# A change to a kernel

A Trainium2 kernel in Tile. Each change is traced through the code before it is run; then its result is given, and at the end why.

## The inputs

From the reference program:

~~~python
kernel_name = 'mk_seq_postln_d1_jaxref_r4_b56138'
_drawn_inputs = setup_inputs
def setup_inputs(seed: int=0):
    np.random.seed(seed)
    _w = jnp.asarray
    def _L0_attn_setup():
        import jax, jax.numpy as jnp
        import numpy as np
        import math
        D_MODEL = 512
        NUM_HEADS = 16
        HEAD_DIM = D_MODEL // NUM_HEADS
        key = jax.random.key(seed)
        k_x, k_wqkv, k_bqkv, k_wo, k_bo = jax.random.split(key, 5)
        B, S = (2, 512)
        scale = 1.0 / math.sqrt(D_MODEL)
        return {'x': jax.random.normal(k_x, (B, S, D_MODEL), dtype=jnp.float32), 'w_qkv': jax.random.normal(k_wqkv, (3 * D_MODEL, D_MODEL), dtype=jnp.float32) * scale, 'b_qkv': jax.random.normal(k_bqkv, (3 * D_MODEL,), dtype=jnp.float32) * 0.01, 'w_out': jax.random.normal(k_wo, (D_MODEL, D_MODEL), dtype=jnp.float32) * scale, 'b_out': jax.random.normal(k_bo, (D_MODEL,), dtype=jnp.float32) * 0.01}
    _L0_attn_in = _L0_attn_setup()
    def _L0_ffn_setup():
        import jax, jax.numpy as jnp
        import numpy as np
        ZERO_POINT = 128.0
        def _dequant(wq, scale):
            return (wq.astype(jnp.float32) - ZERO_POINT) * scale[:, None]
        key = jax.random.key(seed)
        ks = jax.random.split(key, 7)
        H, I = (512, 2048)
        B, S = (2, 512)
        hidden_state = jax.random.normal(ks[0], (B, S, H), dtype=jnp.float32)
        gate_w = jax.random.randint(ks[1], (I, H), 0, 64, dtype=jnp.int32)
        up_w = jax.random.randint(ks[2], (I, H), 0, 64, dtype=jnp.int32)
        down_w = jax.random.randint(ks[3], (H, I), 0, 64, dtype=jnp.int32)
        gate_scale = jax.random.uniform(ks[4], (I,), dtype=jnp.float32) * 0.02
        up_scale = jax.random.uniform(ks[5], (I,), dtype=jnp.float32) * 0.02
        down_scale = jax.random.uniform(ks[6], (H,), dtype=jnp.float32) * 0.02
        return {'hidden_state': hidden_state, 'gate_w': gate_w, 'gate_scale': gate_scale, 'up_w': up_w, 'up_scale': up_scale, 'down_w': down_w, 'down_scale': down_scale}
    _L0_ffn_in = _L0_ffn_setup()
    _d = {'L0_attn_x': _L0_attn_in['x'], 'L0_attn_w_qkv': _L0_attn_in['w_qkv'], 'L0_attn_b_qkv': _L0_attn_in['b_qkv'], 'L0_attn_w_out': _L0_attn_in['w_out'], 'L0_attn_b_out': _L0_attn_in['b_out'], 'L0_ffn_gate_w': _L0_ffn_in['gate_w'], 'L0_ffn_gate_scale': _L0_ffn_in['gate_scale'], 'L0_ffn_up_w': _L0_ffn_in['up_w'], 'L0_ffn_up_scale': _L0_ffn_in['up_scale'], 'L0_ffn_down_w': _L0_ffn_in['down_w'], 'L0_ffn_down_scale': _L0_ffn_in['down_scale']}
    _x0 = _d['L0_attn_x']
    _d['L0_attn_x'] = jax.random.normal(jax.random.fold_in(jax.random.key(seed), 1), (4, 512, 512), dtype=_x0.dtype)
    del _x0
    return _d
def setup_inputs(seed=0):
    import zlib
    import numpy as np
    out = dict(_drawn_inputs(seed))
    spreads = {}
    factors = {}
    for name, (base, spread) in spreads.items():
        noise = np.random.default_rng([zlib.crc32(name.encode()), seed]).standard_normal(out[name].shape)
        drawn = base * np.exp(spread * noise) if base else spread * noise
        out[name] = jnp.asarray(drawn.astype(out[name].dtype))
    for name, factor in factors.items():
        out[name] = (out[name] * factor).astype(out[name].dtype)
    return out
~~~

## The kernel

This version passes the check below.

~~~python
import math
from contextlib import ExitStack
import concourse.bass as bass
import concourse.tile as tile
from concourse import mybir
from concourse.bass import ts
from concourse.masks import make_identity
from concourse._compat import with_exitstack
F32 = mybir.dt.float32
I32 = mybir.dt.int32
AF = mybir.ActivationFunctionType
ALU = mybir.AluOpType
AX = mybir.AxisListType
PSUM = bass.MemoryType.PSUM
EPS = 1e-5
ZERO_POINT = 128.0
MASKED = -3.0e38
@with_exitstack
def tile_attention_ffn_postln(
    ctx: ExitStack,
    tc: tile.TileContext,
    x: bass.AP,
    xT: bass.AP,
    w_qkvT: bass.AP,
    b_qk: bass.AP,
    b_v: bass.AP,
    w_outT: bass.AP,
    b_out: bass.AP,
    gate_wT: bass.AP,
    gate_s: bass.AP,
    up_wT: bass.AP,
    up_s: bass.AP,
    down_wT: bass.AP,
    down_s: bass.AP,
    out: bass.AP,
):
    nc = tc.nc
    P = 128
    B, D, S = xT.shape
    FF = gate_wT.shape[1]
    HD = 32
    NDC = D // P
    NFC = FF // P
    NT = S // P
    QSCALE = 1.0 / math.sqrt(HD)
    const = ctx.enter_context(tc.tile_pool(name="const", bufs=1))
    small = ctx.enter_context(tc.tile_pool(name="small", bufs=4))
    ps2 = ctx.enter_context(tc.tile_pool(name="ps2", bufs=2, space=PSUM))
    pst = ctx.enter_context(tc.tile_pool(name="pst", bufs=2, space=PSUM))
    psa = ctx.enter_context(tc.tile_pool(name="psa", bufs=2, space=PSUM))
    ident = const.tile([P, P], F32, name="ident")
    make_identity(nc, ident)
    mask = const.tile([P, 2, P], F32, name="mask")
    nc.gpsimd.memset(mask, 0.0)
    nc.gpsimd.affine_select(
        out=mask, in_=mask, compare_op=ALU.is_ge, fill=MASKED, base=0,
        pattern=[[0, 2], [-1, P]], channel_multiplier=1,
    )
    eps = const.tile([P, NT], F32, name="eps")
    nc.gpsimd.memset(eps, EPS)
    neghalf = const.tile([P, NT], F32, name="neghalf")
    nc.gpsimd.memset(neghalf, -0.5)
    p1 = tc.tile_pool(name="p1", bufs=2)
    w1 = p1.__enter__()
    def load_xT(b):
        t = w1.tile([P, NDC, S], F32, tag="xT", name=f"xT_{b}", bufs=1)
        nc.sync.dma_start(t, xT[b].rearrange("(c p) s -> p c s", p=P))
        return t
    w_a = const.tile([P, 4 * NDC * D], F32, tag="shared", name="w_attn")
    wqkv = w_a[:, : 3 * NDC * D].rearrange("p (t c e) -> p t c e", t=3, c=NDC)
    wo = w_a[:, 3 * NDC * D :].rearrange("p (c e) -> p c e", c=NDC)
    def load_wqkv(t):
        nc.scalar.dma_start(
            wqkv[:, t], w_qkvT[:, t * D : (t + 1) * D].rearrange("(c p) e -> p c e", p=P)
        )
    xT_now = load_xT(0)
    load_wqkv(0)
    bqk_sb = const.tile([P, 2 * NDC], F32, name="bqk_sb")
    nc.sync.dma_start(bqk_sb, b_qk)
    load_wqkv(1)
    load_wqkv(2)
    bv_sb = const.tile([P, D], F32, name="bv_sb")
    nc.sync.dma_start(bv_sb, b_v.partition_broadcast(P))
    bo_sb = const.tile([P, D], F32, name="bo_sb")
    nc.sync.dma_start(bo_sb, b_out.partition_broadcast(P))
    nc.scalar.dma_start(wo, w_outT.rearrange("(c p) e -> p c e", p=P))
    X = []
    for i in range(B * NT):
        t = const.tile([P, D], F32, tag=f"X{i}", name=f"X{i}")
        nc.sync.dma_start(t, x[ts(i, P), :])
        nc.gpsimd.tensor_tensor(t, t, bo_sb, ALU.add)
        X.append(t)
    gs_sb = const.tile([P, NFC], F32, name="gs_sb")
    nc.sync.dma_start(gs_sb, gate_s)
    us_sb = const.tile([P, NFC], F32, name="us_sb")
    nc.sync.dma_start(us_sb, up_s)
    ds_sb = const.tile([P, D], F32, name="ds_sb")
    nc.sync.dma_start(ds_sb, down_s.partition_broadcast(P))
    wgu = {}
    for name, src in (("g", gate_wT), ("u", up_wT)):
        for c in range(NDC):
            w = const.tile([P, FF], F32, tag=f"w{name}{c}", name=f"w{name}{c}")
            nc.sync.dma_start(w.bitcast(I32), src[ts(c, P), :])
            nc.vector.tensor_scalar(w, w.bitcast(I32), -ZERO_POINT, None, ALU.add)
            wgu[name, c] = w
    q_sb, k_sb, v_sb = {}, {}, {}
    def qk_unit(b, hg, src):
        ps = ps2.tile([P, 2, S], F32, tag="ps2", name=f"qk_{b}_{hg}")
        for t in range(2):
            for c in range(NDC):
                nc.tensor.matmul(
                    ps[:, t, :], wqkv[:, t, c, ts(hg, P)], src[:, c, :],
                    start=(c == 0), stop=(c == NDC - 1),
                )
        q = w1.tile([P, S], F32, tag="qk", name=f"q_{b}_{hg}", bufs=8)
        k = w1.tile([P, S], F32, tag="qk", name=f"k_{b}_{hg}", bufs=8)
        nc.vector.tensor_scalar(
            q, ps[:, 0, :], bqk_sb[:, hg : hg + 1], QSCALE, ALU.add, ALU.mult
        )
        nc.scalar.activation(
            k, ps[:, 1, :], AF.Identity, bias=bqk_sb[:, NDC + hg : NDC + hg + 1]
        )
        q_sb[b, hg], k_sb[b, hg] = q, k
    def v_unit(b, half, src):
        ps = ps2.tile([P, 2, D], F32, tag="ps2", name=f"v_{b}_{half}")
        for j in range(2):
            tt = 2 * half + j
            for c in range(NDC):
                nc.tensor.matmul(
                    ps[:, j, :], src[:, c, ts(tt, P)], wqkv[:, 2, c, :],
                    start=(c == 0), stop=(c == NDC - 1),
                )
            v = w1.tile([P, D], F32, tag="v", name=f"v_{b}_{tt}", bufs=8)
            nc.vector.tensor_tensor(v, ps[:, j, :], bv_sb, ALU.add)
            v_sb[b, tt] = v
    p_sb, pT_sb, av_ps, oT_sb = {}, {}, {}, {}
    def softmax_step(b, hp, qt):
        hg, r0 = hp // 2, (hp % 2) * 2 * HD
        n = (qt + 1) * P
        q, k = q_sb[b, hg], k_sb[b, hg]
        sc = ps2.tile([P, 2, S], F32, tag="ps2", name=f"sc_{b}_{hp}_{qt}")
        for j in range(2):
            r = slice(r0 + j * HD, r0 + (j + 1) * HD)
            nc.tensor.matmul(sc[:, j, :n], q[r, ts(qt, P)], k[r, :n], start=True, stop=True)
        nc.vector.tensor_tensor(sc[:, :, ts(qt, P)], sc[:, :, ts(qt, P)], mask, ALU.add)
        nmax = small.tile([P, 2], F32, tag="nmax", name=f"nmax_{b}_{hp}_{qt}")
        nc.vector.tensor_reduce(nmax, sc[:, :, :n], AX.X, ALU.max, negate=True)
        p = w1.tile([P, 2, S], F32, tag="p", name=f"p_{b}_{hp}_{qt}", bufs=3)
        tot = small.tile([P, 2], F32, tag="tot", name=f"tot_{b}_{hp}_{qt}")
        for j in range(2):
            nc.scalar.activation(
                p[:, j, :n], sc[:, j, :n], AF.Exp,
                bias=nmax[:, j : j + 1], accum_out=tot[:, j : j + 1],
            )
        rtot = small.tile([P, 2], F32, tag="rtot", name=f"rtot_{b}_{hp}_{qt}")
        nc.vector.reciprocal(rtot, tot)
        for j in range(2):
            nc.gpsimd.tensor_scalar(
                p[:, j, :n], p[:, j, :n], rtot[:, j : j + 1], 1.0, ALU.mult, ALU.mult
            )
        p_sb[b, hp, qt] = p
    def transpose_step(b, hp, qt):
        p = p_sb.pop((b, hp, qt))
        n = (qt + 1) * P
        pT = w1.tile([P, 2, S], F32, tag="pT", name=f"pT_{b}_{hp}_{qt}", bufs=2)
        for j in range(2):
            tp = pst.tile([P, S], F32, tag="tp", name=f"tp_{b}_{hp}_{qt}_{j}")
            for kc in range(qt + 1):
                nc.tensor.transpose(tp[:, ts(kc, P)], p[:, j, ts(kc, P)], ident)
            if j == 0:
                nc.vector.tensor_copy(pT[:, j, :n], tp[:, :n])
            else:
                nc.scalar.copy(pT[:, j, :n], tp[:, :n])
        pT_sb[b, hp, qt] = pT
    def av_step(b, hp, qt):
        pT = pT_sb.pop((b, hp, qt))
        hg = hp // 2
        if (b, hg) not in av_ps:
            av_ps[b, hg] = psa.tile([P, S], F32, tag="psa", name=f"av_{b}_{hg}")
        av = av_ps[b, hg]
        for kc in range(qt + 1):
            for j in range(2):
                h = 2 * hp + j
                r = (h % 4) * HD
                nc.tensor.matmul(
                    av[r : r + HD, ts(qt, P)], v_sb[b, kc][:, ts(h, HD)],
                    pT[:, j, ts(kc, P)], start=(kc == 0), stop=(kc == qt),
                )
        if hp % 2 == 1 and qt == NT - 1:
            oT = w1.tile([P, S], F32, tag="oT", name=f"oT_{b}_{hg}", bufs=NDC)
            nc.vector.tensor_copy(oT, av_ps.pop((b, hg)))
            oT_sb[b, hg] = oT
    def layernorm(tag, tiles):
        n = len(tiles)
        mv = small.tile([P, n, 2], F32, tag="mv", name=f"mv_{tag}")
        for i, t in enumerate(tiles):
            st = small.tile([P, 6], F32, tag="st", name=f"st_{tag}_{i}")
            nc.vector.bn_stats(st, t)
            nc.vector.bn_aggr(mv[:, i, :], st)
        var = small.tile([P, n], F32, tag="var", name=f"var_{tag}")
        nc.gpsimd.tensor_tensor(var, mv[:, :, 1], eps[:, :n], ALU.add)
        rstd = small.tile([P, n], F32, tag="rstd", name=f"rstd_{tag}")
        nc.gpsimd.tensor_tensor(rstd, var, neghalf[:, :n], ALU.pow)
        for i, t in enumerate(tiles):
            nc.vector.tensor_scalar(
                t, t, mv[:, i, 0:1], rstd[:, i : i + 1], ALU.subtract, ALU.mult
            )
    def out_proj(b):
        for half in range(NT // 2):
            ps = ps2.tile([P, 2, D], F32, tag="ps2", name=f"op_{b}_{half}")
            tiles = []
            for j in range(2):
                tt = 2 * half + j
                for c in range(NDC):
                    nc.tensor.matmul(
                        ps[:, j, :], oT_sb[b, c][:, ts(tt, P)], wo[:, c, :],
                        start=(c == 0), stop=(c == NDC - 1),
                    )
                t = X[b * NT + tt]
                nc.vector.tensor_tensor(t, ps[:, j, :], t, ALU.add)
                tiles.append(t)
            layernorm(f"a{b}_{half}", tiles)
    steps = [(b, hp, qt) for b in range(B) for hp in range(2 * NDC) for qt in range(NT)]
    per_hg = 2 * NT
    for hg in range(NDC):
        qk_unit(0, hg, xT_now)
    for half in range(NT // 2):
        v_unit(0, half, xT_now)
    AHEAD = 2
    xT_next = None
    for i in range(len(steps) + AHEAD + 1):
        if i < len(steps):
            b, hp, qt = steps[i]
            hg = hp // 2
            if i % per_hg == 0:
                if hg == 0:
                    if b > 0:
                        qk_unit(b, NDC - 1, xT_next)
                    if b + 1 < B:
                        xT_next = load_xT(b + 1)
                elif b + 1 < B:
                    qk_unit(b + 1, hg - 1, xT_next)
                    if hg >= NDC - NT // 2:
                        v_unit(b + 1, hg - (NDC - NT // 2), xT_next)
            softmax_step(b, hp, qt)
        if 0 <= i - AHEAD < len(steps):
            transpose_step(*steps[i - AHEAD])
        if 0 <= i - AHEAD - 1:
            b, hp, qt = steps[i - AHEAD - 1]
            av_step(b, hp, qt)
            if hp == 2 * NDC - 1 and qt == NT - 1:
                out_proj(b)
    p1.__exit__(None, None, None)
    w2 = ctx.enter_context(tc.tile_pool(name="p2", bufs=2))
    w_d = const.tile([P, 4 * NDC * D], F32, tag="shared", name="w_down")
    wd = w_d.rearrange("p (c e) -> p c e", c=NFC)
    for c in range(0, NFC, 4):
        nc.sync.dma_start(
            wd[:, c : c + 4, :].bitcast(I32),
            down_wT[c * P : (c + 4) * P, :].rearrange("(c p) e -> p c e", p=P),
        )
    for c in range(NFC):
        nc.vector.scalar_tensor_tensor(
            wd[:, c, :], wd[:, c, :].bitcast(I32), -ZERO_POINT, ds_sb, ALU.add, ALU.mult
        )
    x1T_sb = {}
    def transpose_x1(b):
        x1T = w2.tile([P, NDC, S], F32, tag="x1T", name=f"x1T_{b}")
        for c in range(NDC):
            tp = pst.tile([P, S], F32, tag="tp", name=f"tx_{b}_{c}")
            for tt in range(NT):
                nc.tensor.transpose(tp[:, ts(tt, P)], X[b * NT + tt][:, ts(c, P)], ident)
            nc.scalar.copy(x1T[:, c, :], tp)
        x1T_sb[b] = x1T
    def gate_up(b):
        x1T = x1T_sb[b]
        hs = []
        for fc in range(NFC):
            ps = ps2.tile([P, 2, S], F32, tag="ps2", name=f"gu_{b}_{fc}")
            for t, name in enumerate(("g", "u")):
                for c in range(NDC):
                    nc.tensor.matmul(
                        ps[:, t, :], wgu[name, c][:, ts(fc, P)], x1T[:, c, :],
                        start=(c == 0), stop=(c == NDC - 1),
                    )
            g = w2.tile([P, S], F32, tag="g", name=f"g_{b}_{fc}", bufs=3)
            nc.scalar.activation(g, ps[:, 0, :], AF.Silu, scale=gs_sb[:, fc : fc + 1])
            h = w2.tile([P, S], F32, tag="h", name=f"h_{b}_{fc}", bufs=NFC + 6)
            nc.vector.scalar_tensor_tensor(
                h, ps[:, 1, :], us_sb[:, fc : fc + 1], g, ALU.mult, ALU.mult
            )
            hs.append(h)
        return hs
    def down(b, hs):
        for tt in range(NT):
            ps = psa.tile([P, D], F32, tag="psa", name=f"dn_{b}_{tt}")
            for fc in range(NFC):
                nc.tensor.matmul(
                    ps, hs[fc][:, ts(tt, P)], wd[:, fc, :],
                    start=(fc == 0), stop=(fc == NFC - 1),
                )
            t = X[b * NT + tt]
            nc.vector.tensor_tensor(t, ps, t, ALU.add)
            layernorm(f"f{b}_{tt}", [t])
            nc.sync.dma_start(out[ts(b * NT + tt, P), :], t)
    transpose_x1(0)
    for b in range(B):
        hs = gate_up(b)
        if b + 1 < B:
            transpose_x1(b + 1)
        down(b, hs)
def kernel(**inputs):
    import numpy as np
    import concourse.bacc as bacc
    from concourse.bass_utils import run_bass_kernel_spmd
    a = {k: np.asarray(v) for k, v in inputs.items()}
    x = a["L0_attn_x"]
    B, S, D = x.shape
    FF = a["L0_ffn_gate_w"].shape[0]
    b_qkv = a["L0_attn_b_qkv"]
    laid = {
        "x": x.reshape(B * S, D),
        "xT": x.transpose(0, 2, 1),
        "w_qkvT": a["L0_attn_w_qkv"].T,
        "b_qk": b_qkv[: 2 * D].reshape(2 * D // 128, 128).T,
        "b_v": b_qkv[2 * D :].reshape(1, D),
        "w_outT": a["L0_attn_w_out"].T,
        "b_out": a["L0_attn_b_out"].reshape(1, D),
        "gate_wT": a["L0_ffn_gate_w"].T,
        "gate_s": a["L0_ffn_gate_scale"].reshape(FF // 128, 128).T,
        "up_wT": a["L0_ffn_up_w"].T,
        "up_s": a["L0_ffn_up_scale"].reshape(FF // 128, 128).T,
        "down_wT": a["L0_ffn_down_w"].T,
        "down_s": a["L0_ffn_down_scale"].reshape(1, D),
    }
    nc = bacc.Bacc("TRN2", target_bir_lowering=False, num_devices=1)
    arrays, args = {}, []
    for name, v in laid.items():
        v = np.ascontiguousarray(v)
        arrays[f"in_{name}_dram"] = v
        args.append(
            nc.dram_tensor(
                f"in_{name}_dram", v.shape, mybir.dt.from_np(v.dtype), kind="ExternalInput"
            ).ap()
        )
    args.append(nc.dram_tensor("out_0_dram", (B * S, D), F32, kind="ExternalOutput").ap())
    with tile.TileContext(nc) as tc:
        tile_attention_ffn_postln(tc, *args)
    r = run_bass_kernel_spmd(nc, [arrays], core_ids=[0])
    return r.results[0]["out_0_dram"].reshape(B, S, D)
~~~

## The check

Each version is built for the chip and then run in the instruction-level simulator with its race detector on. The run must end, and the outputs must be finite and agree with the reference within bounds. A version can fail by a data race, a semaphore race, a deadlock, NaN or inf, wrong values, a read of memory that it has not written, or a refusal by the build. The simulator fills memory that was never written with NaN and refuses most reads of bytes that still belong to an earlier tile. Tile gives a tile its slot at its first write; tiles of one tag take their slots in the order in which the code first writes them, while other ready work may be reordered; a deadlock over slots is found when the kernel is built.

## Change 1, to the kernel above

~~~diff
--- before.py
+++ after.py
@@ -7,6 +7,7 @@
 from concourse.masks import make_identity
 from concourse._compat import with_exitstack
 F32 = mybir.dt.float32
+F32R = mybir.dt.float32r
 I32 = mybir.dt.int32
 AF = mybir.ActivationFunctionType
 ALU = mybir.AluOpType
@@ -15,6 +16,7 @@
 EPS = 1e-5
 ZERO_POINT = 128.0
 MASKED = -3.0e38
+HI, LO = 0, 1
 @with_exitstack
 def tile_attention_ffn_postln(
     ctx: ExitStack,
@@ -42,14 +44,21 @@
     NDC = D // P
     NFC = FF // P
     NT = S // P
+    NP = D // (2 * HD)
     QSCALE = 1.0 / math.sqrt(HD)
     const = ctx.enter_context(tc.tile_pool(name="const", bufs=1))
     small = ctx.enter_context(tc.tile_pool(name="small", bufs=4))
     ps2 = ctx.enter_context(tc.tile_pool(name="ps2", bufs=2, space=PSUM))
-    pst = ctx.enter_context(tc.tile_pool(name="pst", bufs=2, space=PSUM))
-    psa = ctx.enter_context(tc.tile_pool(name="psa", bufs=2, space=PSUM))
+    ps1 = ctx.enter_context(tc.tile_pool(name="ps1", bufs=4, space=PSUM))
+    dram = ctx.enter_context(tc.tile_pool(name="dram", bufs=1, space=bass.MemoryType.DRAM))
+    def bank(name):
+        return ps1.tile([P, S], F32, tag="b1", name=name)
+    def banks2(name):
+        return ps2.tile([P, 2, S], F32, tag="b2", name=name)
     ident = const.tile([P, P], F32, name="ident")
     make_identity(nc, ident)
+    ident_r = const.tile([P, P], F32R, name="ident_r")
+    nc.vector.tensor_copy(ident_r, ident)
     mask = const.tile([P, 2, P], F32, name="mask")
     nc.gpsimd.memset(mask, 0.0)
     nc.gpsimd.affine_select(
@@ -60,248 +69,379 @@
     nc.gpsimd.memset(eps, EPS)
     neghalf = const.tile([P, NT], F32, name="neghalf")
     nc.gpsimd.memset(neghalf, -0.5)
+    def wtile(pool, name, **kw):
+        return pool.tile([P, 4, D], F32R, tag="w", name=name, **kw)
+    def u4(name):
+        return const.tile([P, 2, S], F32R, tag="u4", name=name, bufs=17)
+    def stage(name, dt=F32):
+        return const.tile([P, S], dt, tag="stage", name=name, bufs=4)
+    def split(hi, lo, src, hi_eng="pool", lo_eng="pool"):
+        if hi_eng == "pool":
+            nc.gpsimd.tensor_scalar(hi, src, 1.0, 1.0, ALU.mult, ALU.mult)
+        elif hi_eng == "dve":
+            nc.vector.tensor_copy(hi, src)
+        else:
+            nc.scalar.copy(hi, src)
+        if lo_eng == "pool":
+            nc.gpsimd.tensor_tensor(lo, src, hi.bitcast(F32), ALU.subtract)
+        else:
+            nc.vector.tensor_tensor(lo, src, hi.bitcast(F32), ALU.subtract)
     p1 = tc.tile_pool(name="p1", bufs=2)
     w1 = p1.__enter__()
-    def load_xT(b):
-        t = w1.tile([P, NDC, S], F32, tag="xT", name=f"xT_{b}", bufs=1)
-        nc.sync.dma_start(t, xT[b].rearrange("(c p) s -> p c s", p=P))
-        return t
-    w_a = const.tile([P, 4 * NDC * D], F32, tag="shared", name="w_attn")
-    wqkv = w_a[:, : 3 * NDC * D].rearrange("p (t c e) -> p t c e", t=3, c=NDC)
-    wo = w_a[:, 3 * NDC * D :].rearrange("p (c e) -> p c e", c=NDC)
-    def load_wqkv(t):
-        nc.scalar.dma_start(
-            wqkv[:, t], w_qkvT[:, t * D : (t + 1) * D].rearrange("(c p) e -> p c e", p=P)
-        )
-    xT_now = load_xT(0)
-    load_wqkv(0)
+    q_dram = dram.tile([B, NDC, 2, P, S], F32, name="q_dram")
+    k_dram = dram.tile([B, NDC, 2, P, S], F32, name="k_dram")
+    x1_dram = dram.tile([B * S, D], F32, name="x1_dram")
     bqk_sb = const.tile([P, 2 * NDC], F32, name="bqk_sb")
-    nc.sync.dma_start(bqk_sb, b_qk)
-    load_wqkv(1)
-    load_wqkv(2)
-    bv_sb = const.tile([P, D], F32, name="bv_sb")
-    nc.sync.dma_start(bv_sb, b_v.partition_broadcast(P))
-    bo_sb = const.tile([P, D], F32, name="bo_sb")
-    nc.sync.dma_start(bo_sb, b_out.partition_broadcast(P))
-    nc.scalar.dma_start(wo, w_outT.rearrange("(c p) e -> p c e", p=P))
-    X = []
-    for i in range(B * NT):
-        t = const.tile([P, D], F32, tag=f"X{i}", name=f"X{i}")
-        nc.sync.dma_start(t, x[ts(i, P), :])
-        nc.gpsimd.tensor_tensor(t, t, bo_sb, ALU.add)
-        X.append(t)
-    gs_sb = const.tile([P, NFC], F32, name="gs_sb")
-    nc.sync.dma_start(gs_sb, gate_s)
-    us_sb = const.tile([P, NFC], F32, name="us_sb")
-    nc.sync.dma_start(us_sb, up_s)
-    ds_sb = const.tile([P, D], F32, name="ds_sb")
-    nc.sync.dma_start(ds_sb, down_s.partition_broadcast(P))
-    wgu = {}
-    for name, src in (("g", gate_wT), ("u", up_wT)):
-        for c in range(NDC):
-            w = const.tile([P, FF], F32, tag=f"w{name}{c}", name=f"w{name}{c}")
-            nc.sync.dma_start(w.bitcast(I32), src[ts(c, P), :])
-            nc.vector.tensor_scalar(w, w.bitcast(I32), -ZERO_POINT, None, ALU.add)
-            wgu[name, c] = w
-    q_sb, k_sb, v_sb = {}, {}, {}
-    def qk_unit(b, hg, src):
-        ps = ps2.tile([P, 2, S], F32, tag="ps2", name=f"qk_{b}_{hg}")
-        for t in range(2):
-            for c in range(NDC):
+    bv_sb = const.tile([HD, D // HD], F32, name="bv_sb")
+    bo_sb = w1.tile([P, D], F32, name="bo_sb", bufs=1)
+    wqkv = {}
+    def load_w(t, c, src, tiles):
+        s = stage(f"ws_{t}_{c}")
+        nc.sync.dma_start(s, src)
+        split(tiles[HI][:, c, :], tiles[LO][:, c, :], s, "dve", "dve" if t == 0 else "pool")
+    def weights(t):
+        tiles = [wtile(const, f"wqkv{t}_{h}", bufs=6) for h in (HI, LO)]
+        wqkv[t] = tiles
+        return tiles
+    xs = {}
+    def load_x(b, c, engs=("pool", "pool")):
+        s = stage(f"xs_{b}_{c}")
+        nc.sync.dma_start(s, xT[b, ts(c, P), :])
+        t = u4(f"xT_{b}_{c}")
+        split(t[:, HI, :], t[:, LO, :], s, *engs)
+        xs[b, c] = t
+    NKT = 3
+    k_tiles = []
+    for i in range(NKT):
+        kt = w1.tile([P, 2, S], F32R, name=f"kstack{i}", bufs=1)
+        k_tiles.append(kt)
+    sel = w1.tile([P, 2, S], F32, tag="p", name="sel")
+    nc.gpsimd.memset(sel[96:100], 0.0)
+    for r in (0, 2):
+        nc.gpsimd.affine_select(
+            out=sel[96:100], in_=sel[96:100], compare_op=ALU.not_equal, fill=1.0, base=-r,
+            pattern=[[-1, 2], [0, S]], channel_multiplier=1,
+        )
+    for kt in k_tiles:
+        nc.gpsimd.tensor_scalar(kt[96:100], sel[96:100], 1.0, 1.0, ALU.mult, ALU.mult)
+    MM_US = 0.216
+    def qk_unit(b, t, hg):
+        ps = bank(f"qk_{b}_{t}_{hg}")
+        n = 0
+        for c in range(NDC):
+            for hw, hx in ((HI, HI), (HI, LO), (LO, HI)):
                 nc.tensor.matmul(
-                    ps[:, t, :], wqkv[:, t, c, ts(hg, P)], src[:, c, :],
-                    start=(c == 0), stop=(c == NDC - 1),
+                    ps, wqkv[t][hw][:, c, ts(hg, P)], xs[b, c][:, hx, :],
+                    start=(n == 0), stop=(n == 3 * NDC - 1),
                 )
-        q = w1.tile([P, S], F32, tag="qk", name=f"q_{b}_{hg}", bufs=8)
-        k = w1.tile([P, S], F32, tag="qk", name=f"k_{b}_{hg}", bufs=8)
-        nc.vector.tensor_scalar(
-            q, ps[:, 0, :], bqk_sb[:, hg : hg + 1], QSCALE, ALU.add, ALU.mult
-        )
-        nc.scalar.activation(
-            k, ps[:, 1, :], AF.Identity, bias=bqk_sb[:, NDC + hg : NDC + hg + 1]
-        )
-        q_sb[b, hg], k_sb[b, hg] = q, k
-    def v_unit(b, half, src):
-        ps = ps2.tile([P, 2, D], F32, tag="ps2", name=f"v_{b}_{half}")
+                n += 1
+        st = u4(f"qks_{b}_{t}_{hg}")
+        bias = bqk_sb[:, t * NDC + hg : t * NDC + hg + 1]
+        nc.scalar.activation(st[:, HI, :], ps, AF.Identity, bias=bias)
+        nc.vector.scalar_tensor_tensor(
+            st[:, LO, :], ps, bias, st[:, HI, :].bitcast(F32), ALU.add, ALU.subtract
+        )
+        dst = (q_dram, k_dram)[t][b, hg]
+        nc.sync.dma_start(dst.rearrange("l p s -> p l s"), st.bitcast(F32))
+    vs = {}
+    def v_unit(b, tt):
+        ps = bank(f"v_{b}_{tt}")
+        n = 0
+        for c in range(NDC):
+            for hx, hw in ((HI, HI), (HI, LO), (LO, HI)):
+                nc.tensor.matmul(
+                    ps, xs[b, c][:, hx, ts(tt, P)], wqkv[2][hw][:, c, :],
+                    start=(n == 0), stop=(n == 3 * NDC - 1),
+                )
+                n += 1
+        v = u4(f"v_{b}_{tt}").rearrange("p l s -> p (l s)").rearrange(
+            "p (h l d) -> p h l d", l=2, d=HD
+        )
+        ps3 = ps.rearrange("p (h d) -> p h d", d=HD)
+        nc.scalar.copy(v[:, :, HI, :], ps3)
+        nc.vector.tensor_tensor(v[:, :, LO, :], ps3, v[:, :, HI, :].bitcast(F32), ALU.subtract)
+        vs[b, tt] = v
+    qst, kst = {}, {}
+    def load_qk(t):
+        b, hp = divmod(t, NP)
+        hg, r0 = hp // 2, (hp % 2) * 2 * HD
+        q = w1.tile([P, 2, S], F32R, tag="qstack", name=f"qst_{t}", bufs=2)
+        k = k_tiles[t % NKT]
+        for dst, src, parts in ((q, q_dram, (HI, LO, HI)), (k, k_dram, (HI, HI, LO))):
+            for i, h in enumerate(parts):
+                nc.sync.dma_start(
+                    dst[i * HD : (i + 1) * HD].bitcast(F32),
+                    src[b, hg, h, r0 : r0 + 2 * HD, :].rearrange("(j d) s -> d j s", j=2),
+                )
+        qst[t], kst[t] = q, k
+    nmax, tot = {}, {}
+    def s_unit(t, qt):
+        n = (qt + 1) * P
+        if qt == 0:
+            nmax[t] = small.tile([P, NT, 2], F32, tag="nmax", name=f"nmax_{t}")
+            tot[t] = small.tile([P, NT, 2], F32, tag="tot", name=f"tot_{t}")
+        if qt < 2:
+            sc = bank(f"sc_{t}_{qt}")[:, : 2 * n].rearrange("p (j n) -> p j n", j=2)
+        else:
+            sc = banks2(f"sc_{t}_{qt}")[:, :, :n]
         for j in range(2):
-            tt = 2 * half + j
-            for c in range(NDC):
-                nc.tensor.matmul(
-                    ps[:, j, :], src[:, c, ts(tt, P)], wqkv[:, 2, c, :],
-                    start=(c == 0), stop=(c == NDC - 1),
-                )
-            v = w1.tile([P, D], F32, tag="v", name=f"v_{b}_{tt}", bufs=8)
-            nc.vector.tensor_tensor(v, ps[:, j, :], bv_sb, ALU.add)
-            v_sb[b, tt] = v
-    p_sb, pT_sb, av_ps, oT_sb = {}, {}, {}, {}
-    def softmax_step(b, hp, qt):
-        hg, r0 = hp // 2, (hp % 2) * 2 * HD
-        n = (qt + 1) * P
-        q, k = q_sb[b, hg], k_sb[b, hg]
-        sc = ps2.tile([P, 2, S], F32, tag="ps2", name=f"sc_{b}_{hp}_{qt}")
-        for j in range(2):
-            r = slice(r0 + j * HD, r0 + (j + 1) * HD)
-            nc.tensor.matmul(sc[:, j, :n], q[r, ts(qt, P)], k[r, :n], start=True, stop=True)
+            nc.tensor.matmul(
+                sc[:, j, :], qst[t][0:96, j, ts(qt, P)], kst[t][0:96, j, :n],
+                start=True, stop=True,
+            )
         nc.vector.tensor_tensor(sc[:, :, ts(qt, P)], sc[:, :, ts(qt, P)], mask, ALU.add)
-        nmax = small.tile([P, 2], F32, tag="nmax", name=f"nmax_{b}_{hp}_{qt}")
-        nc.vector.tensor_reduce(nmax, sc[:, :, :n], AX.X, ALU.max, negate=True)
-        p = w1.tile([P, 2, S], F32, tag="p", name=f"p_{b}_{hp}_{qt}", bufs=3)
-        tot = small.tile([P, 2], F32, tag="tot", name=f"tot_{b}_{hp}_{qt}")
+        nm = nmax[t][:, qt, :]
+        nc.vector.tensor_reduce(nm, sc, AX.X, ALU.max, negate=True)
+        nms = small.tile([P, 2], F32, tag="nms", name=f"nms_{t}_{qt}")
+        nc.vector.tensor_scalar(nms, nm, QSCALE, None, ALU.mult)
         for j in range(2):
             nc.scalar.activation(
-                p[:, j, :n], sc[:, j, :n], AF.Exp,
-                bias=nmax[:, j : j + 1], accum_out=tot[:, j : j + 1],
+                sc[:, j, :], sc[:, j, :], AF.Exp, bias=nms[:, j : j + 1], scale=QSCALE,
+                accum_out=tot[t][:, qt, j : j + 1],
             )
-        rtot = small.tile([P, 2], F32, tag="rtot", name=f"rtot_{b}_{hp}_{qt}")
-        nc.vector.reciprocal(rtot, tot)
+    def lse_unit(t):
+        ln = small.tile([P, NT, 2], F32, tag="ln", name=f"ln_{t}")
+        nc.scalar.activation(ln, tot[t], AF.Ln)
+        a = small.tile([P, NT, 2], F32, tag="lse", name=f"lse_{t}")
+        nc.vector.scalar_tensor_tensor(a, ln, -1.0 / QSCALE, nmax[t], ALU.mult, ALU.add)
+        ahl = small.tile([P, NT, 2, 2], F32R, tag="lsehl", name=f"lsehl_{t}")
+        nc.vector.tensor_copy(ahl[:, :, HI, :], a)
+        nc.vector.tensor_tensor(ahl[:, :, LO, :], a, ahl[:, :, HI, :].bitcast(F32), ALU.subtract)
+        ps = bank(f"lset_{t}")
+        for qt in range(NT):
+            nc.tensor.transpose(
+                ps[0:4, ts(qt, P)].bitcast(F32R),
+                ahl[:, qt, :, :].rearrange("p l j -> p (l j)"), ident_r,
+            )
         for j in range(2):
-            nc.gpsimd.tensor_scalar(
-                p[:, j, :n], p[:, j, :n], rtot[:, j : j + 1], 1.0, ALU.mult, ALU.mult
+            nc.scalar.copy(qst[t][96:100, j, :], ps[0:4, :])
+    pT = {}
+    def st_unit(t, kc):
+        n = S - kc * P
+        if kc >= 2:
+            st = bank(f"st_{t}_{kc}")[:, : 2 * n].rearrange("p (j n) -> p j n", j=2)
+        else:
+            st = banks2(f"st_{t}_{kc}")[:, :, :n]
+        for j in range(2):
+            nc.tensor.matmul(
+                st[:, j, :], kst[t][0:100, j, ts(kc, P)], qst[t][0:100, j, kc * P :],
+                start=True, stop=True,
             )
-        p_sb[b, hp, qt] = p
-    def transpose_step(b, hp, qt):
-        p = p_sb.pop((b, hp, qt))
-        n = (qt + 1) * P
-        pT = w1.tile([P, 2, S], F32, tag="pT", name=f"pT_{b}_{hp}_{qt}", bufs=2)
-        for j in range(2):
-            tp = pst.tile([P, S], F32, tag="tp", name=f"tp_{b}_{hp}_{qt}_{j}")
-            for kc in range(qt + 1):
-                nc.tensor.transpose(tp[:, ts(kc, P)], p[:, j, ts(kc, P)], ident)
-            if j == 0:
-                nc.vector.tensor_copy(pT[:, j, :n], tp[:, :n])
-            else:
-                nc.scalar.copy(pT[:, j, :n], tp[:, :n])
-        pT_sb[b, hp, qt] = pT
-    def av_step(b, hp, qt):
-        pT = pT_sb.pop((b, hp, qt))
-        hg = hp // 2
-        if (b, hg) not in av_ps:
-            av_ps[b, hg] = psa.tile([P, S], F32, tag="psa", name=f"av_{b}_{hg}")
-        av = av_ps[b, hg]
-        for kc in range(qt + 1):
-            for j in range(2):
-                h = 2 * hp + j
-                r = (h % 4) * HD
+        p = w1.tile([P, 2, S], F32, tag="p", name=f"p_{t}_{kc}")[:, :, :n]
+        nc.scalar.activation(p, st, AF.Exp, scale=QSCALE)
+        nc.gpsimd.affine_select(
+            out=p[:, :, :P], in_=p[:, :, :P], compare_op=ALU.is_ge, fill=0.0, base=0,
+            pattern=[[0, 2], [1, P]], channel_multiplier=-1,
+        )
+        hl = w1.tile([P, 2, 2, n], F32R, tag=f"pT{kc}", name=f"pT_{t}_{kc}", bufs=1)
+        split(hl[:, HI], hl[:, LO], p, "dve", "pool")
+        pT[t, kc] = hl
+    oT = {}
+    oT_f = {}
+    def av_unit(t, j):
+        b, hp = divmod(t, NP)
+        h = 2 * hp + j
+        hg = h // 4
+        av = bank(f"av_{t}_{j}")
+        n = 0
+        for kc in range(NT):
+            for l in (HI, LO):
                 nc.tensor.matmul(
-                    av[r : r + HD, ts(qt, P)], v_sb[b, kc][:, ts(h, HD)],
-                    pT[:, j, ts(kc, P)], start=(kc == 0), stop=(kc == qt),
+                    av[0:64, kc * P :],
+                    vs[b, kc][:, h, :, :].rearrange("p l d -> p (l d)"),
+                    pT[t, kc][:, l, j, :],
+                    start=(n == 0), stop=(n == 2 * NT - 1),
                 )
-        if hp % 2 == 1 and qt == NT - 1:
-            oT = w1.tile([P, S], F32, tag="oT", name=f"oT_{b}_{hg}", bufs=NDC)
-            nc.vector.tensor_copy(oT, av_ps.pop((b, hg)))
-            oT_sb[b, hg] = oT
-    def layernorm(tag, tiles):
-        n = len(tiles)
-        mv = small.tile([P, n, 2], F32, tag="mv", name=f"mv_{tag}")
-        for i, t in enumerate(tiles):
-            st = small.tile([P, 6], F32, tag="st", name=f"st_{tag}_{i}")
-            nc.vector.bn_stats(st, t)
-            nc.vector.bn_aggr(mv[:, i, :], st)
-        var = small.tile([P, n], F32, tag="var", name=f"var_{tag}")
-        nc.gpsimd.tensor_tensor(var, mv[:, :, 1], eps[:, :n], ALU.add)
-        rstd = small.tile([P, n], F32, tag="rstd", name=f"rstd_{tag}")
-        nc.gpsimd.tensor_tensor(rstd, var, neghalf[:, :n], ALU.pow)
-        for i, t in enumerate(tiles):
-            nc.vector.tensor_scalar(
-                t, t, mv[:, i, 0:1], rstd[:, i : i + 1], ALU.subtract, ALU.mult
-            )
-    def out_proj(b):
-        for half in range(NT // 2):
-            ps = ps2.tile([P, 2, D], F32, tag="ps2", name=f"op_{b}_{half}")
-            tiles = []
-            for j in range(2):
-                tt = 2 * half + j
-                for c in range(NDC):
-                    nc.tensor.matmul(
-                        ps[:, j, :], oT_sb[b, c][:, ts(tt, P)], wo[:, c, :],
-                        start=(c == 0), stop=(c == NDC - 1),
-                    )
-                t = X[b * NT + tt]
-                nc.vector.tensor_tensor(t, ps[:, j, :], t, ALU.add)
-                tiles.append(t)
-            layernorm(f"a{b}_{half}", tiles)
-    steps = [(b, hp, qt) for b in range(B) for hp in range(2 * NDC) for qt in range(NT)]
-    per_hg = 2 * NT
-    for hg in range(NDC):
-        qk_unit(0, hg, xT_now)
-    for half in range(NT // 2):
-        v_unit(0, half, xT_now)
-    AHEAD = 2
-    xT_next = None
-    for i in range(len(steps) + AHEAD + 1):
-        if i < len(steps):
-            b, hp, qt = steps[i]
-            hg = hp // 2
-            if i % per_hg == 0:
-                if hg == 0:
-                    if b > 0:
-                        qk_unit(b, NDC - 1, xT_next)
-                    if b + 1 < B:
-                        xT_next = load_xT(b + 1)
-                elif b + 1 < B:
-                    qk_unit(b + 1, hg - 1, xT_next)
-                    if hg >= NDC - NT // 2:
-                        v_unit(b + 1, hg - (NDC - NT // 2), xT_next)
-            softmax_step(b, hp, qt)
-        if 0 <= i - AHEAD < len(steps):
-            transpose_step(*steps[i - AHEAD])
-        if 0 <= i - AHEAD - 1:
-            b, hp, qt = steps[i - AHEAD - 1]
-            av_step(b, hp, qt)
-            if hp == 2 * NDC - 1 and qt == NT - 1:
-                out_proj(b)
+                n += 1
+        low = w1.tile([HD, S], F32, tag="vlow", name=f"vlow_{t}_{j}")
+        nc.scalar.copy(low, av[HD : 2 * HD, :])
+        if h % 4 == 0:
+            oT_f[b, hg] = w1.tile([P, S], F32, tag="oTf", name=f"oTf_{b}_{hg}")
+        o = oT_f[b, hg]
+        r = (h % 4) * HD
+        nc.vector.scalar_tensor_tensor(
+            o[r : r + HD, :], av[0:HD, :], bv_sb[:, h : h + 1], low, ALU.add, ALU.add
+        )
+        if h % 4 == 3:
+            t4 = u4(f"oT_{b}_{hg}")
+            split(t4[:, HI, :], t4[:, LO, :], o)
+            oT[b, hg] = t4
+    def layernorm(tag, dst, src):
+        st = small.tile([P, 6], F32, tag="st", name=f"st_{tag}")
+        nc.vector.bn_stats(st, src)
+        mv = small.tile([P, 2], F32, tag="mv", name=f"mv_{tag}")
+        nc.vector.bn_aggr(mv, st)
+        var = small.tile([P, 1], F32, tag="var", name=f"var_{tag}")
+        nc.gpsimd.tensor_tensor(var, mv[:, 1:2], eps[:, 0:1], ALU.add)
+        rstd = small.tile([P, 1], F32, tag="rstd", name=f"rstd_{tag}")
+        nc.gpsimd.tensor_tensor(rstd, var, neghalf[:, 0:1], ALU.pow)
+        nc.vector.tensor_scalar(dst, src, mv[:, 0:1], rstd, ALU.subtract, ALU.mult)
+    def out_unit(b, tt):
+        xt = w1.tile([P, D], F32, tag="xres", name=f"xres_{b}_{tt}")
+        nc.sync.dma_start(xt, x[ts(b * NT + tt, P), :])
+        nc.gpsimd.tensor_tensor(xt, xt, bo_sb, ALU.add)
+        ps = bank(f"op_{b}_{tt}")
+        n = 0
+        for c in range(NDC):
+            for ho, hw in ((HI, HI), (HI, LO), (LO, HI)):
+                nc.tensor.matmul(
+                    ps, oT[b, c][:, ho, ts(tt, P)], wo[hw][:, c, :],
+                    start=(n == 0), stop=(n == 3 * NDC - 1),
+                )
+                n += 1
+        nc.vector.tensor_tensor(xt, ps, xt, ALU.add)
+        layernorm(f"a{b}_{tt}", xt, xt)
+        nc.sync.dma_start(x1_dram[ts(b * NT + tt, P), :], xt)
+    tiles = weights(0)
+    for c in range(NDC):
+        load_w(0, c, w_qkvT[ts(c, P), 0:D], tiles)
+        load_x(0, c, ("dve", "dve"))
+    nc.sync.dma_start(bqk_sb, b_qk)
+    for t in (1, 2):
+        tiles = weights(t)
+        for c in range(NDC):
+            load_w(t, c, w_qkvT[ts(c, P), t * D : (t + 1) * D], tiles)
+    nc.sync.dma_start(bv_sb, b_v)
+    nc.sync.dma_start(bo_sb, b_out.partition_broadcast(P))
+    wo = [w1.tile([P, 4, D], F32R, name=f"wo{h}", bufs=1) for h in (HI, LO)]
+    def load_wo():
+        for c in range(NDC):
+            load_w(3, c, w_outT[ts(c, P), :], wo)
+    def qkv_units(b):
+        u = []
+        if b > 0:
+            u.append((0, lambda: [load_x(b, c) for c in range(NDC)]))
+        for hg in range(NDC):
+            for t in range(2):
+                u.append((2.6, lambda t=t, hg=hg: qk_unit(b, t, hg)))
+            u.append((2.6, lambda tt=hg: v_unit(b, tt)))
+        return u
+    fill = []
+    def filler(us):
+        while fill and us > 0:
+            w, f = fill.pop(0)
+            f()
+            us -= w
+    for _, f in qkv_units(0):
+        f()
+    load_wo()
+    NPAIR = B * NP
+    load_qk(0)
+    load_qk(1)
+    for t in range(NPAIR + 2):
+        b, hp = divmod(t, NP)
+        if hp == 0 and b + 1 < B:
+            fill += qkv_units(b + 1)
+        if hp == 2 and b > 0:
+            for tt in range(NT):
+                fill.insert(2 * tt, (2.6, lambda b=b, tt=tt: out_unit(b - 1, tt)))
+        share = sum(w for w, _ in fill) / max(1, (NP - hp) if b < B else 1)
+        s = t < NPAIR
+        st = 0 <= t - 1 < NPAIR
+        av = 0 <= t - 2
+        if av:
+            av_unit(t - 2, 0)
+        if s:
+            s_unit(t, 0)
+            s_unit(t, 1)
+        filler(share / 4)
+        if av:
+            av_unit(t - 2, 1)
+        if st:
+            lse_unit(t - 1)
+        if s:
+            s_unit(t, 2)
+        filler(share / 4)
+        if st:
+            st_unit(t - 1, 0)
+            st_unit(t - 1, 1)
+        if s:
+            s_unit(t, 3)
+        filler(share / 4)
+        if st:
+            st_unit(t - 1, 2)
+            st_unit(t - 1, 3)
+        if t + 2 < NPAIR:
+            load_qk(t + 2)
+        filler(share / 4)
+    for tt in range(NT):
+        out_unit(B - 1, tt)
     p1.__exit__(None, None, None)
     w2 = ctx.enter_context(tc.tile_pool(name="p2", bufs=2))
-    w_d = const.tile([P, 4 * NDC * D], F32, tag="shared", name="w_down")
-    wd = w_d.rearrange("p (c e) -> p c e", c=NFC)
-    for c in range(0, NFC, 4):
-        nc.sync.dma_start(
-            wd[:, c : c + 4, :].bitcast(I32),
-            down_wT[c * P : (c + 4) * P, :].rearrange("(c p) e -> p c e", p=P),
-        )
-    for c in range(NFC):
-        nc.vector.scalar_tensor_tensor(
-            wd[:, c, :], wd[:, c, :].bitcast(I32), -ZERO_POINT, ds_sb, ALU.add, ALU.mult
-        )
-    x1T_sb = {}
+    gs_sb = w2.tile([P, NFC], F32, name="gs_sb", bufs=1)
+    nc.sync.dma_start(gs_sb, gate_s)
+    us_sb = w2.tile([P, NFC], F32, name="us_sb", bufs=1)
+    nc.sync.dma_start(us_sb, up_s)
+    ds_sb = w2.tile([P, D], F32, name="ds_sb", bufs=1)
+    nc.sync.dma_start(ds_sb, down_s.partition_broadcast(P))
+    wf = {}
+    for i, (name, g) in enumerate(
+        [("g", 0), ("u", 0), ("g", 1), ("u", 1), ("g", 2), ("u", 2), ("g", 3), ("u", 3)]
+        + [("d", g) for g in range(4)]
+    ):
+        w = wtile(const, f"w{name}{g}", bufs=6) if i < 6 else wtile(w2, f"w{name}{g}", bufs=6)
+        for c in range(4):
+            s = stage(f"wi_{name}{g}{c}", I32)
+            if name == "d":
+                src = down_wT[ts(4 * g + c, P), :]
+            else:
+                src = {"g": gate_wT, "u": up_wT}[name][ts(c, P), ts(g, D)]
+            nc.sync.dma_start(s, src)
+            nc.vector.tensor_scalar(w[:, c, :], s, -ZERO_POINT, None, ALU.add)
+        wf[name, g] = w
+    X1, x1T = {}, {}
     def transpose_x1(b):
-        x1T = w2.tile([P, NDC, S], F32, tag="x1T", name=f"x1T_{b}")
-        for c in range(NDC):
-            tp = pst.tile([P, S], F32, tag="tp", name=f"tx_{b}_{c}")
+        for tt in range(NT):
+            X1[b, tt] = w2.tile([P, D], F32, tag="x1", name=f"x1_{b}_{tt}", bufs=4)
+            nc.sync.dma_start(X1[b, tt], x1_dram[ts(b * NT + tt, P), :])
+        for c in range(NDC):
+            tp = bank(f"tx_{b}_{c}")
             for tt in range(NT):
-                nc.tensor.transpose(tp[:, ts(tt, P)], X[b * NT + tt][:, ts(c, P)], ident)
-            nc.scalar.copy(x1T[:, c, :], tp)
-        x1T_sb[b] = x1T
+                nc.tensor.transpose(tp[:, ts(tt, P)], X1[b, tt][:, ts(c, P)], ident)
+            t = w2.tile([P, 2, S], F32R, tag="x1T", name=f"x1T_{b}_{c}", bufs=4)
+            nc.scalar.copy(t[:, HI, :], tp)
+            nc.vector.tensor_tensor(t[:, LO, :], tp, t[:, HI, :].bitcast(F32), ALU.subtract)
+            x1T[b, c] = t
     def gate_up(b):
-        x1T = x1T_sb[b]
         hs = []
         for fc in range(NFC):
-            ps = ps2.tile([P, 2, S], F32, tag="ps2", name=f"gu_{b}_{fc}")
-            for t, name in enumerate(("g", "u")):
+            ps = banks2(f"gu_{b}_{fc}")
+            for i, name in enumerate(("g", "u")):
+                n = 0
                 for c in range(NDC):
-                    nc.tensor.matmul(
-                        ps[:, t, :], wgu[name, c][:, ts(fc, P)], x1T[:, c, :],
-                        start=(c == 0), stop=(c == NDC - 1),
-                    )
-            g = w2.tile([P, S], F32, tag="g", name=f"g_{b}_{fc}", bufs=3)
+                    for h in (HI, LO):
+                        nc.tensor.matmul(
+                            ps[:, i, :], wf[name, fc // 4][:, c, ts(fc % 4, P)], x1T[b, c][:, h, :],
+                            start=(n == 0), stop=(n == 2 * NDC - 1),
+                        )
+                        n += 1
+            g = stage(f"g_{b}_{fc}")
             nc.scalar.activation(g, ps[:, 0, :], AF.Silu, scale=gs_sb[:, fc : fc + 1])
-            h = w2.tile([P, S], F32, tag="h", name=f"h_{b}_{fc}", bufs=NFC + 6)
+            hf = stage(f"hf_{b}_{fc}")
             nc.vector.scalar_tensor_tensor(
-                h, ps[:, 1, :], us_sb[:, fc : fc + 1], g, ALU.mult, ALU.mult
+                hf, ps[:, 1, :], us_sb[:, fc : fc + 1], g, ALU.mult, ALU.mult
             )
+            h = u4(f"h_{b}_{fc}")
+            split(h[:, HI, :], h[:, LO, :], hf, "act", "dve")
             hs.append(h)
         return hs
     def down(b, hs):
         for tt in range(NT):
-            ps = psa.tile([P, D], F32, tag="psa", name=f"dn_{b}_{tt}")
+            ps = bank(f"dn_{b}_{tt}")
+            n = 0
             for fc in range(NFC):
-                nc.tensor.matmul(
-                    ps, hs[fc][:, ts(tt, P)], wd[:, fc, :],
-                    start=(fc == 0), stop=(fc == NFC - 1),
-                )
-            t = X[b * NT + tt]
-            nc.vector.tensor_tensor(t, ps, t, ALU.add)
-            layernorm(f"f{b}_{tt}", [t])
+                for h in (HI, LO):
+                    nc.tensor.matmul(
+                        ps, hs[fc][:, h, ts(tt, P)], wf["d", fc // 4][:, fc % 4, :],
+                        start=(n == 0), stop=(n == 2 * NFC - 1),
+                    )
+                    n += 1
+            t = w2.tile([P, D], F32, tag="y", name=f"y_{b}_{tt}")
+            nc.vector.tensor_tensor(t, ps, ds_sb, ALU.mult)
+            x1 = stage(f"x1r_{b}_{tt}")
+            nc.sync.dma_start(x1, x1_dram[ts(b * NT + tt, P), :])
+            nc.vector.tensor_tensor(t, t, x1, ALU.add)
+            layernorm(f"f{b}_{tt}", t, t)
             nc.sync.dma_start(out[ts(b * NT + tt, P), :], t)
     transpose_x1(0)
     for b in range(B):
@@ -323,7 +463,7 @@
         "xT": x.transpose(0, 2, 1),
         "w_qkvT": a["L0_attn_w_qkv"].T,
         "b_qk": b_qkv[: 2 * D].reshape(2 * D // 128, 128).T,
-        "b_v": b_qkv[2 * D :].reshape(1, D),
+        "b_v": b_qkv[2 * D :].reshape(D // 32, 32).T,
         "w_outT": a["L0_attn_w_out"].T,
         "b_out": a["L0_attn_b_out"].reshape(1, D),
         "gate_wT": a["L0_ffn_gate_w"].T,
~~~

### Trace

1. Inventory, in diff order.
- Constants `F32R`, `HI, LO`, `NP = D // (2*HD)` = 8.
- Pools: `ps2` 2 slots of 2 banks, `ps1` 4 slots of 1 bank, a DRAM pool; `ident_r`.
- `wtile` (tag `w`), `u4` (17 slots), `stage` (4 slots), `split`.
- `q_dram`, `k_dram`, `x1_dram`; three `kstack` tiles with selector rows 96:100.
- `qk_unit`, `v_unit`, `load_qk`, `s_unit`, `lse_unit`, `st_unit`, `av_unit`, `layernorm`, `out_unit`.
- New pipeline with `fill`; phase 2 with integer weights in F32R and the down scale applied after the matmul; host `b_v` as [32, 16].

2. PSUM space. `ps2` takes 2×2 = 4 banks and `ps1` 4, so 8 of 8. Each matmul output is at most 512 fp32. For `qt` = 1, `2*n` = 512, one bank; for `kc` = 2, n = 256, also one bank. This fits.

3. SBUF bytes per partition.
- const: `w` 6×8192 = 49152, `u4` 17×4096 = 69632, `stage` 8192, identities and mask 2048, small constants 160: 129184.
- `small`: nine tags of 4×32 and `lsehl` 4×64: 1408.
- p1: `bo_sb` 2048, kstacks 12288, `p` 8192, `qstack` 8192, `pT0..3` 8192+6144+4096+2048 = 20480, `vlow`, `oTf`, `xres` 4096 each, `wo` 16384: 79872.
- Total 210464 against about 212,800, which leaves about 2,300.
- p2: `w` 49152, `x1` 8192, `x1T` 16384, `y` 4096, scales 2176: 80000. Total 210592. Both phases fit, narrowly.

4. Do the kstacks share one slot? They carry `name=f"kstack{i}", bufs=1` and no tag. The default tag is the variable name; with an explicit name the natural reading is that the name stands for it, as `wo{h}` inside a list comprehension also needs. If `kt` were the tag, the three tiles would contend for one slot. The printed code does not settle the builder's default, so this remains a risk.

5. Selector rows. `affine_select` with `base=-r`, pattern `[-1,2]`, multiplier 1 gives p − j − r and fills 1.0 where that is zero. With p counted from partition 96, row p is 1 for p = j and p = j+2. `lset` rows run (l j): row j is HI, row 2+j is LO. So each head picks HI and LO of its own statistic. `sel[96:100]` is fully memset before it is read. Whether the channel is counted from the operand's start is not printed; a channel counted from partition zero would give an unnormalised softmax. The operand-relative count is the ordinary one.

6. Stacked contraction. q rows hold HI, LO, HI and k rows HI, HI, LO, giving hi·hi + lo·hi + hi·lo. DMA: `dst[i*32:(i+1)*32]` is [32, 2, 512], the source `(j d) s -> d j s` is [32, 2, 512]. `s_unit` reads 0:96; `st_unit` reads 0:100 after `nc.scalar.copy(qst[t][96:100, j, :], ps[0:4, :])`, all 512 columns having been transposed over four `qt`. No unwritten row is read.

7. Softmax algebra. `nm` = −max, `nms` = QSCALE·nm. `a` = −ln(tot)/QSCALE − max, so exp(QSCALE·(s+a)) is the normalised probability. Unscaled q is correct because `scale=QSCALE` moved to Exp. The mask on S^T keeps q − k ≥ 0 in the diagonal block. Without a mask before Exp the future scores have order one, so there is no overflow. The algebra holds.

8. `av_unit`. The first matmul, kc = 0, covers all 512 columns with start; later kc write `av[0:64, kc*P:]` and accumulate. The Trainium skill's PSUM page says a matmul without the first flag adds where the bit is set, and every column was set by the first. Rows 0:32 use V hi and 32:64 V lo; `low` moves rows 32:64 to partition 0, and the vector op takes one PSUM tensor and one SBUF tensor. `bv_sb[:, h]` is [d, h] after the host transpose, and probabilities sum to one. This closes.

9. Two starts in one bank for `sc` (`qt` < 2) and `st` (`kc` ≥ 2): does the second destroy the first? The same page says only bits are cleared, not data, and neither group accumulates. Closed.

10. `qstack` has 2 slots, yet `load_qk(t + 2)` precedes `st_unit(t)` in code. At t = 0 the write of q2 waits for q0, released after `st_unit(0)` in iteration 1. That needs `lse_unit(0)`, banks, `pT` and kstack 0, none behind q2 in a tag's order. Other ready work may go ahead, so the wait is met. kstack: t+2 overwrites t−1 (mod 3), whose `st_unit` was written just before. At the last trips t+2 < 32 stops loading.

11. `u4` slots. `share/4` stays below one 2.6 unit, so each filler pops one unit.
- Batch b, hp = 0: v[b−1] 4, v[b] 4, oT[b−1] 3, xT[b+1] 4, then `v_unit(b+1,0)` 1, giving 16, and one transient `qks`: 17.
- hp = 1: `oT[b-1,3]` comes after the last reads of v[b−1]; before their release the count is 17.
- hp = 2: the queue is out0, v2, out1, qk, out2, qk, out3, v3. Four are popped: v[b] 4, oT[b−1] 4, xT 4, v 3, qks 1 = 16.
- hp = 3: out2, then `oT[b,0]`, persistent 16; the last qk makes 17; out3 frees four; v3 follows.
The transient is freed by its DRAM store. Seventeen is exactly enough; no cycle.

12. Other slots. `pT{kc}` has one buffer; both `av_unit(t-2, …)` precede `st_unit(t-1)` in code. `oTf` has two, released by `split`. Phase 2 `h` takes 16 of 17; batch b+1 waits for `down(b)`, earlier in code. `w`: six const tiles reuse wqkv slots after the last `qkv_units`; g3, u3 and d0..3 fill the six of p2. No deadlock.

13. DRAM order. `q_dram` and `k_dram` parts of batch b+1 are stored by hp = 3, and read from `load_qk(8(b+1))` at hp = 6. `x1_dram` is written by each `out_unit` before phase 2 reads it. These are pool tiles, so Tile orders them.

14. Operand legality. GpSimd operands are all SBUF: PSUM sources are split by ACT and DVE, outside `split`. The F32R transpose has input, identity and output all F32R. Compute producers of matmul operands write F32R; only `load_qk` uses `.bitcast(F32)` on the destination, carrying bits already rounded in `st`. A builder check on such a producer is not printed. Same-dtype DMA from sync performs no cast, which the DMA page requires.

15. FFN values. Weights −128..−65 are exact, activations are split hi and lo, `ds_sb` multiplies output columns, and the gate and up scales stay per partition. `n` counters reach `2*NFC - 1` = 31 and `2*NDC - 1` = 7. The final batches: t = 32, 33 run only `av_unit` and `lse/st`, then `out_unit(3)`. Correct.

16. Weighing. No fault is certain. The remaining risks are the untagged kstacks, the channel origin of the selector, and the bitcast DMA into F32R. The riskiest access is `qst[t][0:100, …]` in `st_unit`, closed by the copy into rows 96:100 in `lse_unit`; the tightest resource is `u4`, closed by 16 held plus one transient. The forecast is a pass.

Verdict before the run: it passes the check (chance of passing: 73 in 100).

### Result

The version passed the check.

## Why change 1 passed

A near version was refused by the build:

~~~text
ValueError: I-152: Engine Pool is invalid for TensorScalarPtr instruction. Must be DVE. A scalar_tensor_tensor runs only on the Vector engine (DVE), and the compiler refuses the program. Use nc.vector.scalar_tensor_tensor
  line 488, in kernel: tile_attention_ffn_postln(tc, *args)
  line 305, in tile_attention_ffn_postln: load_w(t, c, w_qkvT[ts(c, P), t * D : (t + 1) * D], tiles)
  line 103, in load_w: split(tiles[HI][:, c, :], tiles[LO][:, c, :], s, "dve", "dve" if t == 0 else "pool")
  line 86, in split: nc.gpsimd.scalar_tensor_tensor(
~~~

From that version to this one:

~~~diff
--- before.py
+++ after.py
@@ -84,7 +84,5 @@
             nc.scalar.copy(hi, src)
         if lo_eng == "pool":
-            nc.gpsimd.scalar_tensor_tensor(
-                lo, hi.bitcast(F32), -1.0, src, ALU.mult, ALU.add
-            )
+            nc.gpsimd.tensor_tensor(lo, src, hi.bitcast(F32), ALU.subtract)
         else:
             nc.vector.tensor_tensor(lo, src, hi.bitcast(F32), ALU.subtract)
@@ -395,5 +393,5 @@
     def transpose_x1(b):
         for tt in range(NT):
-            X1[b, tt] = w2.tile([P, D], F32, tag="x1", name=f"x1_{b}_{tt}", bufs=5)
+            X1[b, tt] = w2.tile([P, D], F32, tag="x1", name=f"x1_{b}_{tt}", bufs=4)
             nc.sync.dma_start(X1[b, tt], x1_dram[ts(b * NT + tt, P), :])
         for c in range(NDC):
@@ -418,7 +416,7 @@
                         )
                         n += 1
-            g = w2.tile([P, S], F32, tag="g", name=f"g_{b}_{fc}")
+            g = stage(f"g_{b}_{fc}")
             nc.scalar.activation(g, ps[:, 0, :], AF.Silu, scale=gs_sb[:, fc : fc + 1])
-            hf = w2.tile([P, S], F32, tag="hf", name=f"hf_{b}_{fc}")
+            hf = stage(f"hf_{b}_{fc}")
             nc.vector.scalar_tensor_tensor(
                 hf, ps[:, 1, :], us_sb[:, fc : fc + 1], g, ALU.mult, ALU.mult
@@ -441,5 +439,7 @@
             t = w2.tile([P, D], F32, tag="y", name=f"y_{b}_{tt}")
             nc.vector.tensor_tensor(t, ps, ds_sb, ALU.mult)
-            nc.vector.tensor_tensor(t, t, X1[b, tt], ALU.add)
+            x1 = stage(f"x1r_{b}_{tt}")
+            nc.sync.dma_start(x1, x1_dram[ts(b * NT + tt, P), :])
+            nc.vector.tensor_tensor(t, t, x1, ALU.add)
             layernorm(f"f{b}_{tt}", t, t)
             nc.sync.dma_start(out[ts(b * NT + tt, P), :], t)
~~~

The change adds many low-part subtractions on Pool through `split`, whose default is `lo_eng="pool"`. It could break on which instructions Pool accepts. The passing line is `nc.gpsimd.tensor_tensor(lo, src, hi.bitcast(F32), ALU.subtract)`: a plain two-tensor op with `lo`, `src` and `hi` all in SBUF, so the ban on Pool touching PSUM is not met. PSUM sources are split elsewhere, by `nc.scalar.copy` (in `qk_unit`, `nc.scalar.activation`) and Vector ops. The kernel before the change already ran `nc.gpsimd.tensor_tensor` (with `ALU.add` and `ALU.pow`) and passed.

The near version computed the same value, src − hi, with `nc.gpsimd.scalar_tensor_tensor`. The build refused it: I-152, "Engine Pool is invalid for TensorScalarPtr instruction. Must be DVE". The traceback passes through `load_w` and ends in `split`, at the first case where the low part goes to Pool, t = 1. So the replaced call is exactly what the message names. The rule, that scalar_tensor_tensor runs only on the Vector engine, comes from the message. The version's other `scalar_tensor_tensor` calls all go to `nc.vector`. That the operand memory or slots would also have passed in the near version is not run.

On a chip. No chip run of this version is shown, and a pass in the simulator leaves that open.

The trace in hindsight. Step 14 came closest to the deciding point, but it tested Pool operands for memory and dtype and never asked whether each instruction kind is allowed on Pool, the check on which the near version was refused. Steps 3, 11 and 12 recount correctly: 210464 and 210592 bytes against about 212,800, and 17 `u4` slots enough. Steps 4, 5 and 14 rested on builder or instruction behaviour not printed (the tag taken from `name`, the channel origin, the bitcast DMA into F32R). The pass settles that none of the three fails the check here.

To carry over. When a change moves elementwise work to Pool, check the instruction kind as well as the operand memory: scalar_tensor_tensor is refused there, while this kernel's two-tensor subtract on SBUF operands builds.
